# A change to a kernel

A Trainium2 kernel in raw Bass. Each change is traced through the code before it is run; then its result is given, and at the end why.

## The inputs

From the reference program:

~~~python
kernel_name = 'mk_decoder_preln_d2_seqx_r8_fa7af5'
~~~

The reference program's inputs, by name, type and shape:

~~~text
x: float32 [32, 64, 512]
ctx_4096: float32 [32, 64, 512]
mask_1x1xSxS2_ff0: float32 [1, 1, 64, 64]
mask_SxS2_bk0: bool [64, 64]
L0_attn_q_weight: float32 [512, 512]
L0_attn_q_scale: float32 [512]
L0_attn_k_weight: float32 [128, 512]
L0_attn_k_scale: float32 [128]
L0_attn_v_weight: float32 [128, 512]
L0_attn_v_scale: float32 [128]
L0_attn_o_weight: float32 [512, 512]
L0_attn_o_scale: float32 [512]
L0_xattn_Wq: float32 [4096, 512]
L0_xattn_Wk: float32 [1024, 512]
L0_xattn_Wv: float32 [1024, 512]
L0_xattn_Wo: float32 [512, 4096]
L0_xattn_q_norm_w: float32 [128]
L0_xattn_k_norm_w: float32 [128]
L0_ffn_c1_w: float32 [16, 512]
L0_ffn_c2_w: float32 [1792, 16]
L0_ffn_w1: float32 [1792, 512]
L0_ffn_w2t: float32 [1792, 512]
L1_attn_Wqkv: float32 [512, 544]
L1_attn_Wo: float32 [512, 512]
L1_xattn_w_q: float32 [512, 512]
L1_xattn_w_k: float32 [128, 512]
L1_xattn_w_v: float32 [128, 512]
L1_xattn_w_out: float32 [512, 512]
L1_ffn_weight: float32 [512, 512]
L1_ffn_lora_A: float32 [8, 512, 16]
L1_ffn_lora_B: float32 [8, 16, 512]
L1_ffn_gw1: float32 [32, 512]
L1_ffn_gb1: float32 [32]
L1_ffn_ln_gamma: float32 [32]
L1_ffn_ln_beta: float32 [32]
L1_ffn_gw2: float32 [8, 32]
L1_ffn_gb2: float32 [8]
~~~

## The kernel

This version passes the check below. Parts that the changes do not touch are left out, as marked.

~~~python
from contextlib import ExitStack
import numpy as np
import concourse.bass as bass
from concourse import mybir
F32 = mybir.dt.float32
F32R = mybir.dt.float32r
U8 = mybir.dt.uint8
ALU = mybir.AluOpType
ACT = mybir.ActivationFunctionType
AX_X = mybir.AxisListType.X
P = 128
D = 512
KC = D // P
TOK = 2048
TILES = TOK // P
ST = 4
# ... lines 17 to 26 left out
        self.sem, self.base, self.per = sem, base, per
    def at(self, i, k):
        return i * self.per + (self.base + k)
# ... lines 30 to 50 left out
def products(eng, out, pairs):
    steps = []
    for lhs, rhs in pairs:
        if isinstance(lhs, tuple) and isinstance(rhs, tuple):
            steps += [(lhs[0], rhs[0]), (lhs[0], rhs[1]), (lhs[1], rhs[0])]
        elif isinstance(lhs, tuple):
            steps += [(lhs[0], rhs), (lhs[1], rhs)]
        elif isinstance(rhs, tuple):
# ... lines 59 to 64 left out
def x_tile(X, i, t):
    at = i % NST if isinstance(i, int) else i
    return X[:, bass.ds((at * ST + t) * D, D)]
class LayerNorm:
    FIRST = {name: n + 1 for n, name in enumerate(
        ("stat0", "aggr0", "stat1", "aggr1", "inv0", "stat2", "aggr2", "inv1", "stat3", "aggr3", "inv2", "inv3"))}
    def __init__(self, mem, X, ident, eps, wrap=0, width=STOK, xn=None, by_tile=False, groups=NST, kept=None, had=False,
                 small=None, stats=None, on_act=False):
        self.X, self.ident, self.eps, self.wrap = X, ident, eps, wrap
# ... lines 74 to 98 left out
    def vector_first(self, eng, banks):
        def stat(t):
            eng.bn_stats(self.stats[:, t, :], x_tile(self.X, 0, t)).then_inc(self.first_stat.sem, 1)
            eng.wait_ge(self.first_stat.sem, self.first_stat.at(0, self.FIRST[f"stat{t}"]))
            eng.bn_aggr(self.mv[:, t, :], self.stats[:, t, :]).then_inc(self.first_stat.sem, 1)
        def normed(t):
# ... lines 105 to 107 left out
            eng.tensor_scalar(self.xn[:, t, :], x_tile(self.X, 0, t), self.mv[:, t, 0:1],
                              self.rstd[:, t:t + 1], ALU.subtract, ALU.mult).then_inc(self.xn_ready.sem, 1)
# ... lines 110 to 124 left out
    def vector_stat(self, eng, i, t):
        eng.bn_stats(self.stats[:, t, :], x_tile(self.X, i, t)).then_inc(self.stat.sem, 1)
# ... lines 127 to 131 left out
    def vector_inverse(self, eng, i):
        eng.wait_ge(self.sd_ready.sem, self.sd_ready.at(i, 1))
        eng.reciprocal(self.rstd[:, :], self.sd[:, :]).then_inc(self.stat.sem, 1)
        if self.on_act:
            eng.wait_ge(self.stat.sem, self.stat.at(i, 2 * ST + 1))
            eng.scalar_tensor_tensor(self.sd[:, :], self.mv[:, :, 0], -1.0, self.rstd[:, :], ALU.mult, ALU.mult)\
               .then_inc(self.stat.sem, 1)
    def scalar_xn(self, eng, i, t):
# ... lines 140 to 142 left out
        eng.activation(self.xn[:, t, :], x_tile(self.X, i, t), ACT.Identity, bias=self.sd[:, t:t + 1],
                       scale=self.rstd[:, t:t + 1]).then_inc(self.xn_ready.sem, 1)
    def vector_xn(self, eng, i, t):
        if t == 0:
            self.vector_inverse(eng, i)
        self.normed(eng, i, t)
    def normed(self, eng, i, t):
        if t == 0:
            eng.wait_ge(self.stat.sem, self.stat.at(i, self.inverse))
            eng.wait_ge(self.turned.sem, self.turned.before(i))
        eng.tensor_scalar(self.xn[:, t, :], x_tile(self.X, i, t), self.mv[:, t, 0:1],
                          self.rstd[:, t:t + 1], ALU.subtract, ALU.mult).then_inc(self.xn_ready.sem, 1)
    def scalar_sd(self, eng, i):
        eng.wait_ge(self.stat.sem, self.stat.at(i, 2 * ST))
        eng.activation(self.sd[:, :], self.mv[:, :, 1], ACT.Sqrt, bias=self.eps[:, 0:1])\
           .then_inc(self.sd_ready.sem, 1)
    def tensor_turn(self, eng, i, t, bank):
        eng.wait_ge(self.xn_ready.sem, self.xn_ready.at(i, t + 1))
        for k in range(KC):
            last = eng.transpose(bank[:, k * P:(k + 1) * P], self.xn[:, t, k * P:(k + 1) * P],
                                 self.ident[:, :])
        last.then_inc(self.turned.sem, 1)
    def _part(self, a, t):
        return a[:, :, self.off + t * P:self.off + (t + 1) * P]
    def buffers(self, i):
        return self.other if i in self.in_other else (self.hi, self.lo)
    def scalar_hi(self, eng, i, t, bank):
        eng.wait_ge(self.turned.sem, self.turned.at(i, t + 1))
        eng.activation(self._part(self.buffers(i)[0] if self.in_other else self.hi, t), bank[:, :].rearrange("p (k n) -> p k n", k=KC),
                       ACT.Copy).then_inc(self.hi_ready.sem, 1)
    def vector_lo(self, eng, i, t, bank):
        hi, lo = self.buffers(i) if self.in_other else (self.hi, self.lo)
        eng.wait_ge(self.hi_ready.sem, self.hi_ready.at(i, t + 1))
        eng.tensor_tensor(self._part(lo, t), bank[:, :].rearrange("p (k n) -> p k n", k=KC),
                          self._part(hi, t).bitcast(F32), ALU.subtract)\
           .then_inc(self.lo_ready.sem, 1)
    def scalar_wrap(self, eng, i):
        eng.wait_ge(self.hi_ready.sem, self.hi_ready.at(i, 1))
        eng.activation(self.hi[:, :, STOK:], self.hi[:, :, 0:self.wrap].bitcast(F32), ACT.Copy)\
           .then_inc(self.hi_ready.sem, 1)
    def vector_wrap(self, eng, i):
        eng.wait_ge(self.lo_ready.sem, self.lo_ready.at(i, 1))
        eng.tensor_copy(self.lo[:, :, STOK:], self.lo[:, :, 0:self.wrap].bitcast(F32))\
           .then_inc(self.lo_ready.sem, 1)
def small_attention(nc, signals, kinds, X, consts, drams, prefix, early=None, out=None, lead=None):
    ident, eps, ones, headmask = consts["ident"], consts["eps"], consts["ones"], consts["headmask"]
    sign, pair = kinds == ("sign",), kinds == ("alibi", "cross")
    assert sign or pair
    NG = NST * len(kinds)
    kind = [kinds[i // NST] for i in range(NG)]
    NX = NG + (NST if pair else 0)
    NP = 2 * ST
    RING = 8
# ... lines 196 to 201 stand in the diff
        mem = Memory(ctx, nc, prefix, signals)
        parts = 1 if sign else 2
        Wq, Wk, Wv, rk, rq, rv = (lead[name] for name in ("Wq", "Wk", "Wv", "rk", "rq", "rv"))
        if sign:
            Wo, ro = lead["Wo"], lead["ro"]
            xn = mem.sb("xn", [P, ST, D])
        else:
            Wo = [mem.sb(f"Wo{n}", [P, KC, D], F32R) for n in range(parts)]
            ro = mem.sb("o_raw", [P, KC, D])
        if pair:
            cth = mem.sb("ctxT_hi", [P, KC, STOK], F32R)
            ctl = mem.sb("ctxT_lo", [P, KC, STOK], F32R)
            craw = mem.sb("ctxT_raw", [P, 2, STOK])
        qT = mem.sb("qT", [P, 2, KC, STOK])
        Kbd = mem.sb("Kbd", [P, 2, SB, 4, SEQ])
        vT = mem.sb("vT", [P, STOK])
        Vbd = mem.sb("Vbd", [P, 2, SB, 4, 2 * HD])
        T = mem.sb("T", [P, RING, CH, SEQ])
        PT = mem.sb("PT", [P, PTS, 2, 2, P])
        oh = lead["oh"]
        ol = lead["ol"] if pair else mem.sb("oT_lo", [P, 2, KC, P], F32R)
        if pair:
            table = mem.sb("alibi", [P, 2, 2, CH, SEQ])
        mx = mem.sb("row_max", [P, 4, CH])
        rs = mem.sb("row_sum", [P, 2, 2 * CH])
        ri = mem.sb("row_inv", [P, 2, 2, CH])
        if sign:
            ln = LayerNorm(mem, X, ident, eps, by_tile=True, groups=NX, xn=xn, kept=lead["xnT"], stats=consts["stats"])
        else:
            mbias = mem.sb("mask_bias", [P, SEQ])
            mraw = mem.sb("mask_raw", [P, SEQ], U8)
            ln = LayerNorm(mem, X, ident, eps, groups=NX, xn=lead["xn"], kept=lead["xnT"], had=True, stats=consts["stats"], on_act=True)
        if sign:
            scraw = mem.sb("scales_raw", [P, KC + 2])
            scp = mem.sb("scales_mean", [P, KC + 2])
            qs = mem.sb("q_scale", [P, KC])
            osc = mem.sb("o_scale", [P, D])
            sum_q = vT
            ysc = [r[:, :, :].rearrange("p k n -> p (k n)") for r in (rv, rk)]
            unused = mem.sb("unused_root", [P, 1])
            sum_k = mem.sb("k_abs_sum", [P, P])
            sum_v = mem.sb("v_abs_sum", [P, P])
            sum_o = rk[:, :, :].rearrange("p k n -> p (k n)")
# ... lines 245 to 251 stand in the diff
        O = mem.ps("O")
        n_small = 16 * (2 if sign else 4)
        small = mem.sig("small_landed", n_small, 1)
        w_landed = [mem.sig(f"weight_landed_{n}", 16, 1 if sign else 3, 16 if pair and n < 3 else 0) for n in range(4)]
        w_hi = mem.sig("weights_hi", 4 if sign else 27, 1, len(LEAD) if pair else 0)
        w_lo = mem.sig("weights_lo", 0 if sign else 25, 1, len(LEAD) if pair else 0)
        w_lo_v = mem.sig("weights_lo_by_vector", 0 if sign else 2, 1)
        w_abs = mem.sig("weights_abs", 4 if sign else 0, 1)
        w_sum = mem.sig("weights_summed", 2 if sign else 0, 1)
        pre_pe = mem.sig("prologue_pe", 2 if sign else 0, 1)
        if sign:
            x_first = mem.sig("x_landed_first", 16, 1)
            x_second = mem.sig("x_landed_second", 16, 1)
            x_rest = mem.sig("x_landed_rest", 16, 1)
            constants = mem.sig("constants_landed", 32, 1)
            e_landed = mem.sig("early_landed", 16 * 3, 1)
            e_hi, e_lo = mem.sig("early_hi", 3 * KC, 1), mem.sig("early_lo", 3 * KC, 1)
        PRE = 5 if sign else 2
        pre = mem.sig("prologue_vector", PRE, 1)
        pre_pool = mem.sig("prologue_pool", 7 if sign else 1, 1)
        def sig(name, per):
            return mem.sig(name, per, NG)
        k_done, kbd_ready = sig("k_product", 1), sig("kbd_ready", 1)
        q_done, q_ready = sig("q_product", KC), sig("q_ready", KC)
        vt_done, vt_ready = sig("vT_product", 1), sig("vT_ready", 1)
        v_done, v_ready = sig("v_turned", 1), sig("v_ready", 1)
        s_done = mem.sig("scores", ST * NG + 1, 1)
        def scores_made(s):
            return s_done, s_done.at(0, s + 1 if s < 2 else 2 + s // 2)
        s_read = sig("scores_read", 0 if sign else 2 * NP)
        summed = sig("vector_chain", NP)
        inv_ready = sig("inverse_sums", NP)
        norm_ready = sig("probabilities", 2 * NP)
        max_ready = sig("row_max_ready", 2 * NP)
        sub_ready = sig("shifted", 2 * NP)
        exp_ready = sig("exponentials", 2 * NP)
        t_done, pt_ready = sig("probs_turned", 2 * NP), sig("PT_ready", 2 * NP)
        pv_done = sig("values_product", ST)
        oh_ready, ol_ready = sig("oT_hi_ready", ST), sig("oT_lo_ready", ST)
        y_done = sig("y_product", ST)
        y_added = sig("y_added", ST * (2 if sign else 1))
        y_kept = sig("y_kept", ST if sign else 0)
        if pair:
            ctx_landed = mem.sig("ctx_landed", 32)
            cth_ready, ctl_ready = mem.sig("ctx_hi_ready", KC), mem.sig("ctx_lo_ready", KC)
        PK = lambda w: w[:, :, :]
        raws = [(rk, Wk), (rq, Wq), (rv, Wv), (ro, Wo)]
        if sign:
            pieces = {(0, name): (PK(raw), [PK(w[0])], n) for n, (name, (raw, w)) in enumerate(zip("kqvo", raws))}
            piece_order = [(0, name) for name in "kqvo"]
# ... lines 302 to 315 left out
        def weight_slots(s):
            found = [(1, name) for at, name in ((NP * 2 + 3, "k"), (NP * 2 + 4, "q0"), (NP * 2 + 5, "v"), (NP * 2 + 7, "q1"),
                                                (NP * 3 + 1, "q2"), (NP * 3 + 2, "q3"), (NP * 4 + 5, "o0"), (NP * 4 + 5, "o1"),
                                                (NP * 4 + 5, "o2"), (NP * 4 + 5, "o3")) if at == s]
            found += [(2, name) for at, name in ((NP * 6 + 3, "k"), (NP * 6 + 4, "q0"), (NP * 6 + 5, "v"), (NP * 6 + 6, "q1"),
                                                 (NP * 6 + 7, "q2"), (NP * 7, "q3"), (NP * 8 + 6, "o")) if at == s]
# ... lines 322 to 341 left out
        def freed(item):
# ... lines 343 to 358 left out
            return (y_kept if sign else y_added), (y_kept if sign else y_added).at(i, c + 1)
# ... lines 360 to 371 left out
        def stats_slots(i):
            late = {NG + 1: {NP * 7 + 2: (0, 1), NP * 7 + 3: (2, 3)}, NG + 2: {NP * 7 + 7: (0, 1), NP * 8: (2, 3)},
                    NG + 3: {NP * 8 + 3: (0, 1), NP * 8 + 4: (2,), NP * 8 + 5: (3,)}}
            return late[i] if i > NG else {NP * (i - 2) + 3: (0, 1), NP * (i - 2) + 4: (2, 3)}
        def norm_slots(i):
            late = {NG + 1: {NP * 7 + 5: (0, 1), NP * 7 + 6: (2, 3)}, NG + 2: {NP * 8 + 2: (0, 1, 2, 3)},
                    NG + 3: {NP * 8 + 5: (0, 1, 2, 3)}}
            return late[i] if i > NG else {NP * (i - 2) + 6: (0, 1), NP * (i - 2) + 7: (2, 3)}
        def sd_slot(i):
            late = {NG + 1: NP * 7 + 4, NG + 2: NP * 8 + 1, NG + 3: None}
            return late[i] if i > NG else NP * (i - 2) + 5
        def stage_slots(i):
            return {NP * (i - 2) + 6: (0, 1), NP * (i - 2) + 8: (2, 3)}
# ... lines 385 to 395 left out
        def _(eng):
# ... lines 397 to 402 left out
            if sign:
# ... lines 404 to 407 left out
                eng.dma_start(osc[:, :], drams[0]["o_scale"].partition_broadcast(P)).then_inc(small.sem, 16)
# ... lines 409 to 419 left out
                    eng.dma_start(table[half * SEQ:(half + 1) * SEQ, :, :, :, :], drams[0]["alibi"])\
                       .then_inc(small.sem, 16)
                    eng.dma_start(mraw[half * SEQ:(half + 1) * SEQ, :], drams[1]["mask"]).then_inc(small.sem, 16)
                load_weight(0, 3)
                load_context(NST, 0)
                for n, name in enumerate(("k", "q3", "v", "o3")):
                    eng.wait_ge(w_lo.sem, w_lo.at(0, BY_POOL.index((0, name)) + 1))
                    load_weight(1, n)
                for i in range(NST, NG):
                    for half in range(2):
                        if i > NST or half > 0:
                            eng.wait_ge(cth_ready.sem, cth_ready.at(i - NST, 2 * half))
                            eng.wait_ge(ctl_ready.sem, ctl_ready.at(i - NST, 2 * half))
                            load_context(i, half)
                    if i == NST:
                        for n, name in enumerate(("k", "q3", "v")):
                            eng.wait_ge(w_lo.sem, w_lo.at(0, BY_POOL.index((1, name)) + 1))
                            load_weight(2, n)
                    if i == NST + 2:
                        eng.wait_ge(w_lo.sem, w_lo.at(0, BY_POOL.index((1, "o3")) + 1))
                        eng.wait_ge(w_lo_v.sem, w_lo_v.at(0, len(BY_VECTOR)))
                        load_weight(2, 3)
                        experts.load(eng)
                experts.store(eng)
        @block.scalar
        def _(eng):
            def keep(item):
                i, name = item
                if i in ("act", "vec"):
                    if i == "act" and name[:2] == "sd":
                        ln.scalar_sd(eng, int(name[2:]))
                    elif i == "act":
                        experts.scalar_link(eng, name)
                    return
                bank = bank_of[item]
                if name[0] == "x":
                    ln.scalar_hi(eng, i, int(name[1]), bank)
                elif i >= NG:
                    experts.scalar_keep(eng, i - NG, name, bank)
                elif name == "k":
                    eng.wait_ge(k_done.sem, k_done.at(i, 1))
                    for h in range(4):
                        m = headmask[:, h:h + 1]
                        last = eng.activation(Kbd[:, i % 2, :, h, :], bank[:, :].rearrange("p (b s) -> p b s", b=SB),
                                              ACT.Copy, scale=m)
                    last.then_inc(kbd_ready.sem, 1)
                elif name[0] == "q":
                    c = int(name[1])
                    eng.wait_ge(q_done.sem, q_done.at(i, c + 1))
                    if i == 0 and c == 0 and sign:
# ... lines 470 to 476 stand in the diff
                        eng.wait_ge(pre.sem, pre.at(0, PRE))
                    elif i > 0 or t > 1:
                        eng.wait_ge(y_added.sem, y_added.at(*((i, 2 * t - 2) if t > 1 else (i - 1, 2 * (ST + t) - 2))))
                    eng.activation(ysc[t % 2], bank[:, :], ACT.Copy).then_inc(y_kept.sem, 1)
                elif name == "vt":
                    eng.wait_ge(vt_done.sem, vt_done.at(i, 1))
                    eng.activation(vT[:, :], bank[:, :], ACT.Copy).then_inc(vt_ready.sem, 1)
                elif name == "vp":
                    eng.wait_ge(v_done.sem, v_done.at(i, 1))
                    if i == 0:
                        eng.wait_ge(pre_pool.sem, pre_pool.at(0, 1))
                    for e in range(2):
                        rows = slice(e * SEQ, (e + 1) * SEQ)
                        last = eng.activation(Vbd[rows, i % 2, :, :, e * HD:(e + 1) * HD],
                                              bank[rows, :].rearrange("p (b j d) -> p b j d", b=SB, j=4), ACT.Copy)
                    last.then_inc(v_ready.sem, 1)
            def exponent(u):
                eng.wait_ge(sub_ready.sem, sub_ready.at(0, u + 1))
                eng.activation(T[:, u % RING, :, :], T[:, u % RING, :, :], ACT.Exp).then_inc(exp_ready.sem, 1)
            def keep_PT(u):
                eng.wait_ge(t_done.sem, t_done.at(0, u + 1))
                if u >= PTS:
                    eng.wait_ge(pv_done.sem, pv_done.at(0, (u - PTS) // PTS + 1))
                eng.activation(PT[:, u % PTS, :, :, :], TP[:, :].rearrange("p (g c n) -> p g c n", c=2, g=2), ACT.Copy)\
                   .then_inc(pt_ready.sem, 1)
            def keep_o(n):
                i, t = divmod(n, ST)
                eng.wait_ge(pv_done.sem, pv_done.at(0, n + 1))
                if n >= 2:
                    eng.wait_ge(y_done.sem, y_done.at(0, n - 1))
                eng.activation(oh[:, t % 2, :, :], O[:, :].rearrange("p (c n) -> p c n", c=KC), ACT.Copy,
                               scale=scp[:, KC + 1:KC + 2] if sign else 1.0).then_inc(oh_ready.sem, 1)
            def weight_hi(g, name):
                raw, w, n = pieces[g, name]
                eng.wait_ge(w_landed[n].sem, w_landed[n].at(g, 16))
                used = NST * g - 1
                if g > 0 and name == "k":
                    eng.wait_ge(k_done.sem, k_done.at(used, 1))
                elif g > 0 and name == "v":
                    eng.wait_ge(vt_done.sem, vt_done.at(used, 1))
                elif g > 0 and name[0] == "q":
                    eng.wait_ge(q_done.sem, q_done.at(used, int(name[1]) + 1))
                elif g > 0:
                    eng.wait_ge(y_done.sem, y_done.at(used, ST))
                eng.activation(w[0], raw, ACT.Sign if sign else ACT.Copy).then_inc(w_hi.sem, 1)
            def weight_abs(n):
                raw, _ = raws[n]
                eng.wait_ge(w_hi.sem, w_hi.at(0, n + 1))
                eng.activation(PK(raw), PK(raw), ACT.Abs).then_inc(w_abs.sem, 1)
            def stage_context(i, k):
# ... lines 527 to 556 left out
            for s in range(SLOTS):
# ... lines 558 to 577 left out
                if sign and s in EARLY:
                    n = EARLY[s]
# ... lines 580 to 589 left out
                    for k in stage_slots(i).get(s, ()):
                        stage_context(i, k)
            if pair:
                experts.scalar_rest(eng, TP, O)
        @block.gpsimd
        def _(eng):
            def weight_lo(g, name):
                raw, w, _ = pieces[g, name]
                eng.wait_ge(w_hi.sem, w_hi.at(0, PIECE[g, name] + 1))
                eng.tensor_tensor(w[1], raw, w[0].bitcast(F32), ALU.subtract).then_inc(w_lo.sem, 1)
            def stage_context(i, k):
                eng.wait_ge(cth_ready.sem, cth_ready.at(i - NST, k + 1))
                if i > NST:
                    eng.wait_ge(vt_done.sem, vt_done.at(i, 0))
                eng.tensor_tensor(ctl[:, k, :], craw[:, k % 2, :], cth[:, k, :].bitcast(F32), ALU.subtract)\
                   .then_inc(ctl_ready.sem, 1)
            def shift(u):
                eng.wait_ge(max_ready.sem, max_ready.at(0, u + 1))
                row = T[:, u % RING, :, :]
                eng.tensor_tensor(row, row, mx[:, u % 4, :].unsqueeze(2).to_broadcast([P, CH, SEQ]), ALU.subtract)\
                   .then_inc(sub_ready.sem, 1)
            eng.memset(Vbd[:, :, :, :, :], 0.0).then_inc(pre_pool.sem, 1)
            def normalize(u):
                s, r = divmod(u, 2)
                eng.wait_ge(inv_ready.sem, inv_ready.at(0, s + 1))
                row = T[:, u % RING, :, :]
                eng.tensor_tensor(row, row, ri[:, s % 2, r, :].unsqueeze(2).to_broadcast([P, CH, SEQ]), ALU.mult)\
                   .then_inc(norm_ready.sem, 1)
            def add_chunks(n, dst, count):
                raw, _ = raws[n]
                eng.wait_ge(w_abs.sem, w_abs.at(0, n + 1))
                eng.tensor_tensor(dst, raw[:, 0, :], raw[:, 1, :], ALU.add).then_inc(pre_pool.sem, 1)
                eng.tensor_tensor(raw[:, 2, :], raw[:, 2, :], raw[:, 3, :], ALU.add).then_inc(pre_pool.sem, 1)
                eng.wait_ge(pre_pool.sem, pre_pool.at(0, count + 2))
                eng.tensor_tensor(dst, dst, raw[:, 2, :], ALU.add).then_inc(pre_pool.sem, 1)
            if sign:
                add_chunks(1, sum_q[:, :], 1)
                eng.wait_ge(w_sum.sem, w_sum.at(0, 1))
                add_chunks(3, sum_o[:, :], 4)
                def add_y(i, t):
                    yt = ysc[t % 2]
                    if (i, t) == (0, 0):
                        eng.wait_ge(pre.sem, pre.at(0, PRE))
                    eng.wait_ge(y_kept.sem, y_kept.at(i, t + 1))
                    eng.tensor_tensor(yt, yt, osc[:, :], ALU.mult).then_inc(y_added.sem, 1)
                    eng.wait_ge(y_added.sem, y_added.at(i, 2 * t + 1))
                    xt = x_tile(X, i, t)
                    eng.tensor_tensor(xt, xt, yt, ALU.add).then_inc(y_added.sem, 1)
                for s in range(1, SLOTS + 1):
                    if s < LASTP + 1:
# ... lines 640 to 646 stand in the diff
                            ln.normed(eng, i, t)
                    if s - 1 in EARLY:
                        n = EARLY[s - 1]
                        hi, lo, raw = early_of[n]
                        eng.wait_ge(e_hi.sem, e_hi.at(0, n + 1))
                        eng.tensor_tensor(lo, raw, hi.bitcast(F32), ALU.subtract).then_inc(e_lo.sem, 1)
            else:
                for s in range(SLOTS):
                    if s < LASTP:
                        shift(2 * s)
                        shift(2 * s + 1)
                    for item in weight_slots(s - 1):
                        if item not in BY_VECTOR and item[1][0] == "o":
                            weight_lo(*item)
                    if 0 < s < LASTP + 1:
                        normalize(2 * s - 2)
                        normalize(2 * s - 1)
                    if 1 <= s <= KC:
                        weight_lo(0, f"o{s - 1}")
                    for item in weight_slots(s):
                        if item not in BY_VECTOR and item[1][0] != "o":
                            weight_lo(*item)
                    for i in range(NST, NG):
                        for k in stage_slots(i).get(s, ()):
                            stage_context(i, k)
                experts.pool_rest(eng)
        @block.vector
        def _(eng):
            count = [0]
            def step(ins):
                count[0] += 1
                ins.then_inc(pre.sem, 1)
                eng.wait_ge(pre.sem, pre.at(0, count[0]))
            def scores_of(u):
                s, r = divmod(u, 2)
                return S[r][:, :].rearrange("p (g a h s) -> p a g h s", g=2, a=2, s=SEQ)[:, s % 2]
            def by_pair(x):
                return x.rearrange("p (g h) s -> p g h s", g=2)
            def over_keys(x):
                return by_pair(x.unsqueeze(2).to_broadcast([P, CH, SEQ]))
            def take_scores(u):
                s, r = divmod(u, 2)
                made, count = scores_made(s)
                eng.wait_ge(made.sem, count)
                if u >= RING:
                    eng.wait_ge(t_done.sem, t_done.at(0, u - RING + 1))
                extra = table[:, s % 2, r, :, :] if kind[s // NP] == "alibi" else mbias[:, :].unsqueeze(1).to_broadcast([P, CH, SEQ])
                eng.tensor_tensor(by_pair(T[:, u % RING, :, :]), scores_of(u), by_pair(extra), ALU.add).then_inc(s_read.sem, 1)
            def find_max(u):
                eng.wait_ge(s_read.sem, s_read.at(0, u + 1))
                if u >= 4:
                    eng.wait_ge(sub_ready.sem, sub_ready.at(0, u - 3))
                eng.reduce_max(mx[:, u % 4, :], T[:, u % RING, :, :], AX_X).then_inc(max_ready.sem, 1)
            def max_pair(s):
                made, count = scores_made(s)
                eng.wait_ge(made.sem, count)
                for u in (2 * s, 2 * s + 1):
                    eng.reduce_max(mx[:, u % 4, :].rearrange("p (g h) -> p g h", g=2), scores_of(u), AX_X).then_inc(max_ready.sem, 1)
            def shift_pair(s):
                for u in (2 * s, 2 * s + 1):
                    eng.wait_ge(max_ready.sem, max_ready.at(0, u + 1))
                    if u >= RING:
                        eng.wait_ge(t_done.sem, t_done.at(0, u - RING + 1))
                    eng.tensor_tensor(by_pair(T[:, u % RING, :, :]), scores_of(u), over_keys(mx[:, u % 4, :]),
                                      ALU.subtract).then_inc(sub_ready.sem, 1)
            def invert(s):
                at = 2 * s % RING
                eng.wait_ge(exp_ready.sem, exp_ready.at(0, 2 * s + 2))
                eng.reduce_sum(rs[:, s % 2, :], T[:, at:at + 2, :, :].rearrange("p u h s -> p (u h) s"), AX_X)\
                   .then_inc(summed.sem, 1)
                eng.wait_ge(summed.sem, summed.at(0, s + 1))
                if s >= 2:
                    eng.wait_ge(norm_ready.sem, norm_ready.at(0, 2 * s - 2))
                eng.reciprocal(ri[:, s % 2, :, :].rearrange("p u h -> p (u h)"), rs[:, s % 2, :])\
                   .then_inc(inv_ready.sem, 1)
            def low_o(n):
                t = n % ST
                eng.wait_ge(oh_ready.sem, oh_ready.at(0, n + 1))
                src = O[:, :].rearrange("p (c n) -> p c n", c=KC)
                if sign:
                    eng.scalar_tensor_tensor(ol[:, t % 2, :, :], src, scp[:, KC + 1:KC + 2],
                                             oh[:, t % 2, :, :].bitcast(F32), ALU.mult, ALU.subtract)\
                       .then_inc(ol_ready.sem, 1)
                else:
                    eng.tensor_tensor(ol[:, t % 2, :, :], src, oh[:, t % 2, :, :].bitcast(F32), ALU.subtract)\
                       .then_inc(ol_ready.sem, 1)
            def take(item):
                i, name = item
                if i in ("act", "vec"):
                    if i == "vec":
                        experts.vector_link(eng, name)
                    return
                bank = bank_of[item]
                if i >= NG and name[0] != "x":
                    experts.vector_take(eng, i - NG, name, bank)
                elif name == "o_scale":
                    eng.wait_ge(pre_pe.sem, pre_pe.at(0, 2))
                    step(eng.tensor_scalar(ysc[0], bank[:, :], 1.0 / D, 1e-8, ALU.mult, ALU.max))
                    step(eng.tensor_tensor(osc[:, :], osc[:, :], ysc[0], ALU.mult))
                elif name[0] == "x":
# ... lines 747 to 756 stand in the diff
                eng.reduce_sum(dst[:, :], PK(raw).rearrange("p k n -> p n k"), AX_X).then_inc(w_sum.sem, 1)
            def weight_lo(item):
                raw, w, _ = pieces[item]
                eng.wait_ge(w_hi.sem, w_hi.at(0, PIECE[item] + 1))
                eng.tensor_tensor(w[1], raw, w[0].bitcast(F32), ALU.subtract).then_inc(w_lo_v.sem, 1)
            def next_stats(i):
                for t in range(ST):
                    ln.vector_stat(eng, i, t)
                ln.vector_var(eng, i)
            if sign:
                eng.wait_ge(x_first.sem, x_first.at(0, 16))
            if sign:
                ln.vector_first(eng, [bank_of[0, f"x{t}"] for t in range(ST)])
                weight_sum(0, sum_k)
                eng.wait_ge(x_second.sem, x_second.at(0, 16))
            next_stats(1)
            if sign:
                weight_sum(2, sum_v)
                eng.wait_ge(pre_pe.sem, pre_pe.at(0, 1))
                eng.wait_ge(small.sem, small.at(0, n_small))
                step(eng.tensor_scalar(scp[:, :], O[:, 0:KC + 2], 1.0 / D, 1e-8, ALU.mult, ALU.max))
                step(eng.tensor_tensor(scp[:, :], scp[:, :], scraw[:, :], ALU.mult))
                step(eng.tensor_scalar(qs[:, :], scp[:, 0:KC], scp[:, KC:KC + 1], HD ** -0.5, ALU.mult, ALU.mult))
            for t in range(ST):
                ln.vector_xn(eng, 1, t)
            if pair:
                eng.wait_ge(small.sem, small.at(0, n_small))
            for s in range(SLOTS):
                if s > 0:
                    for item in filled(s - 1, 1):
                        if item not in taken_early(s - 1, 1):
                            take(item)
                for i in range(2, NG + 1 if pair else 0):
                    if 0 in norm_slots(i).get(s, ()):
                        ln.vector_inverse(eng, i)
                if s < LASTP:
                    if sign:
                        max_pair(s)
                    else:
                        take_scores(2 * s)
                        take_scores(2 * s + 1)
                if s < LASTP:
                    if sign:
                        shift_pair(s)
                    else:
                        find_max(2 * s)
                        find_max(2 * s + 1)
                for item in weight_slots(s - 1):
                    if item in BY_VECTOR:
                        weight_lo(item)
# ... lines 807 to 817 left out
                if pair and s == NP + 3:
                    step(eng.tensor_copy(mbias[:, :], mraw[:, :]))
                    step(eng.tensor_scalar(mbias[:, :], mbias[:, :], 1.0, float(np.finfo(np.float32).max),
                                           ALU.subtract, ALU.mult))
                for i in range(2, NX):
                    for t in stats_slots(i).get(s, ()):
                        if sign and i == 2 and t == 0:
                            eng.wait_ge(x_rest.sem, x_rest.at(0, 16))
                        if i >= NST:
                            eng.wait_ge(y_added.sem, y_added.at(i - NST, t + 1))
# ... lines 828 to 830 left out
                    for t in norm_slots(i).get(s, ()):
                        if sign and t == 0:
                            ln.vector_inverse(eng, i)
                        elif not sign and i > NG:
# ... lines 835 to 841 left out
        def _(eng):
# ... lines 843 to 851 left out
            def make(item):
# ... lines 853 to 859 left out
                elif bank_no[item] >= len(G):
# ... lines 861 to 864 left out
                elif name[0] == "x":
                    ln.tensor_turn(eng, i, int(name[1]), bank)
                elif i >= NG:
# ... lines 868 to 870 left out
                elif name == "k":
# ... lines 872 to 882 left out
                elif name[0] == "q":
# ... lines 884 to 892 left out
                elif name == "vt":
# ... lines 894 to 898 left out
                elif name == "vp":
# ... lines 900 to 907 left out
                else:
# ... lines 909 to 913 left out
                    products(eng, bank[:, :], [((oh[:, t % 2, k, :], ol[:, t % 2, k, :]),
                                                part(Wo, lambda w: w[:, k, :])) for k in range(KC)])\
                        .then_inc(y_done.sem, 1)
            def scores(s):
                i, p = divmod(s, NP)
# ... lines 919 to 997 left out
def attention_plan(groups, experts):
    n = 2 * ST
    plan = []
    for i in range(groups + 1):
# ... lines 1002 to 1009 left out
        elif j < groups:
# ... lines 1011 to 1033 left out
        at, y = n * groups, groups - 1
# ... lines 1035 to 1056 left out
def sparse_ffn(nc, signals, X, consts, a, lead, nexts):
# ... lines 1058 to 1060 left out
    with ExitStack() as ctx:
# ... lines 1062 to 1074 left out
        I = [mem.ps(f"I{n}") for n in range(2)]
# ... lines 1076 to 1125 left out
        y_added = mem.sig("y_added", ST)
# ... lines 1127 to 1195 left out
        def _(eng):
            def ranked(i, u):
                eng.wait_ge(eq_ready.sem, eq_ready.at(i, u + 1))
                e = E1[:, u % 3, :, :]
                eng.tensor_tensor(e, e, rank[:, :].unsqueeze(1).to_broadcast([P, QB, BLK]), ALU.mult)\
# ... lines 1201 to 1216 left out
        def _(eng):
# ... lines 1218 to 1221 left out
            def add_last_y(i, at):
                eng.wait_ge(o_done.sem, o_done.before(i))
                xt = x_tile(X, at, ST - 1)
                eng.tensor_tensor(xt, xt, Y[(ST - 1) % 2][:, :], ALU.add).then_inc(y_added.sem, 1)
            def vector_pass(i, more, fresh, before):
# ... lines 1227 to 1233 left out
                for s in range(NU + 3):
# ... lines 1235 to 1245 left out
                    if 0 <= u < NU:
# ... lines 1247 to 1259 left out
                        eng.scalar_tensor_tensor(HM[:, t % 2, q * QW:(q + 1) * QW], H[u % 2][:, 0:QW], 0.0,
                                                 e.rearrange("p b s -> p (b s)"), ALU.max, ALU.mult)\
# ... lines 1262 to 1281 left out
                    if s - 8 == NQ * t and 0 <= t < ST - 1:
                        eng.wait_ge(o_done.sem, o_done.at(i, NQ * (t + 1)))
                        xt = x_tile(X, i, t)
                        eng.tensor_tensor(xt, xt, Y[t % 2][:, :], ALU.add).then_inc(y_added.sem, 1)
# ... lines 1286 to 1295 left out
        def second(eng, i, u, inside=None):
# ... lines 1297 to 1299 left out
            if q == 0:
                if t >= 2:
                    eng.wait_ge(y_added.sem, y_added.at(i, t - 1))
                else:
                    eng.wait_ge(y_added.sem, y_added.before(i))
# ... lines 1305 to 1386 left out
class Experts:
# ... lines 1388 to 1390 left out
        self.X, self.a, self.out, self.ln = X, a, out, ln
# ... lines 1392 to 1395 left out
        at = {"landing": 0, "work": 0}
# ... lines 1397 to 1468 left out
    def x_part(self, m, k, at=slice(0, STOK)):
        hi, lo = self.ln.buffers(NGX + m)
        return hi[:, k, at], lo[:, k, at]
    def make(self, eng, m, name, bank):
# ... lines 1473 to 1478 left out
        elif name == "ga":
            products(eng, bank[0:GW, :], [((self.GATE[0][:, k, :], self.GATE[1][:, k, :]), self.x_part(m, k))
                                          for k in range(KC)]).then_inc(self.r_done.sem, 1)
        elif name == "gb":
# ... lines 1483 to 1489 left out
        elif name == "gt":
            self.gate_turn(eng, 0, bank)
        elif name == "gp":
# ... lines 1493 to 1509 left out
    def scalar_keep(self, eng, m, name, bank):
# ... lines 1511 to 1513 left out
        elif name == "ga":
# ... lines 1515 to 1518 left out
        elif name == "gt":
# ... lines 1520 to 1540 left out
    def vector_take(self, eng, m, name, bank):
        if name == "gb":
            eng.wait_ge(self.h_done.sem, self.h_done.at(m, 1))
            eng.tensor_tensor(self.h[:, m * ST:(m + 1) * ST, :], bank[:, 0:ST * GW].rearrange("p (t g) -> p t g", g=GW),
                              self.params[:, 0, :].unsqueeze(1).to_broadcast([P, ST, GW]), ALU.add)\
# ... lines 1546 to 1549 left out
        elif name == "gp":
            self.choose(eng, 0, bank)
        elif name[0] == "m":
            t = int(name[1])
            eng.wait_ge(self.m_done.sem, self.m_done.at(m, t + 1))
            xt = x_tile(self.X, m, t)
            eng.tensor_tensor(xt, xt, bank[:, :], ALU.add).then_inc(self.m_added.sem, 1)
    def over(self, x, b, n):
        return x.unsqueeze(2).to_broadcast([P, self.width(b), n])
    def center(self, eng, b):
# ... lines 1560 to 1563 left out
        self.step(eng, eng.tensor_scalar(m1, m1, 1.0 / GW, None, ALU.mult))
        self.step(eng, eng.tensor_tensor(x, x, self.over(m1, b, GW), ALU.subtract))
    def vector_link(self, eng, name):
# ... lines 1567 to 1572 left out
        else:
# ... lines 1574 to 1577 left out
            self.step(eng, eng.tensor_tensor(x, x, self.over(self.rstd[:, 0:n], b, GW), ALU.mult))
            self.step(eng, eng.tensor_tensor(x, x, par(1), ALU.mult))
            self.step(eng, eng.tensor_tensor(x, x, par(2), ALU.add))
            self.step(eng, eng.tensor_scalar(x, x, 0.0, None, ALU.max))
    def choose(self, eng, b, bank):
# ... lines 1583 to 1587 left out
        self.step(eng, eng.tensor_tensor(g, bank[:, 0:n * NE].rearrange("p (t n) -> p t n", n=NE),
                                         self.gb2.unsqueeze(1).to_broadcast([P, n, NE]), ALU.add))
        for k, (src, pick) in enumerate(((g, first), (g2, second))):
            best = self.best[:, k, 0:n]
            if k:
                self.step(eng, eng.scalar_tensor_tensor(g2, first, -3.0e38, g, ALU.mult, ALU.add))
            self.step(eng, eng.reduce_max(best, src, AX_X))
            self.step(eng, eng.tensor_tensor(z, src, self.over(best, b, NE), ALU.is_equal))
            self.step(eng, eng.tensor_tensor(z, z, ranks, ALU.mult))
# ... lines 1597 to 1632 left out
    def vector_rest(self, eng, TP, O, banks):
# ... lines 1634 to 1636 left out
        self.step(eng, eng.tensor_scalar(p[:, 0, :], e, 1.0, None, ALU.add))
        self.step(eng, eng.reciprocal(p[:, 0, :], p[:, 0, :]))
        self.step(eng, eng.tensor_tensor(p[:, 1, :], e, p[:, 0, :], ALU.mult))
        for k in range(2):
            pick = self.oh[:, k, :, :]
            last = eng.tensor_tensor(pick, pick, p[:, k, :].unsqueeze(2).to_broadcast([P, TILES, NE]), ALU.mult)
# ... lines 1643 to 1649 left out
        for k in range(2):
            pick = self.oh[:, k, :, :]
            eng.tensor_tensor(pick, pick, self.allowed[:, k, :].unsqueeze(1).to_broadcast([P, TILES, NE]), ALU.mult)\
               .then_inc(fin.sem, 1)
        eng.wait_ge(fin.sem, fin.at(0, 3))
        eng.tensor_tensor(self.wt, self.oh[:, 0, :, :], self.oh[:, 1, :, :], ALU.add).then_inc(fin.sem, 1)
        def weigh(n):
# ... lines 1657 to 1659 left out
            eng.tensor_tensor(self.tw[:, n, :], self.tmp[:, m, :], (TP, O)[n % 2][:, :], ALU.mult).then_inc(self.tw_ready.sem, 1)
        weigh(0)
        weigh(1)
        for n, m in enumerate(self.ORDER):
            for t in range(ST):
# ... lines 1665 to 1669 left out
                xt = x_tile(self.X, m, t)
                eng.tensor_tensor(xt, xt, self.lora_bank(n, t, banks), ALU.add).then_inc(self.z_added.sem, 1)
    def lora_bank(self, n, t, banks):
        return banks[2 + t] if n == 0 else banks[((n - 1) * ST + t) % 6]
    def tensor_rest(self, eng, TP, O, banks, free, weights_ready):
# ... lines 1675 to 1700 left out
        def lora(n):
            eng.wait_ge(self.th_ready.sem, self.th_ready.at(n, 1))
            for t in range(ST):
# ... lines 1704 to 1707 left out
                elif q >= ST + 2:
# ... lines 1709 to 1722 left out
NG = 8
# ... lines 1724 to 1727 left out
def cross_attention(nc, signals, X, consts, a, early, room, lead):
# ... lines 1729 to 1737 left out
    YT = (2, 3, 0, 1)
    AFTER = {1: (0, 0), 2: (0, 1), 3: (0, 2), 4: (0, 3), 5: (1, 0), 6: (1, 1), 7: (1, 2)}
    LAST_X = (1, 3)
    with ExitStack() as ctx:
# ... lines 1742 to 1802 left out
        y_done, y_added = sig("y_product", 2 * ST), sig("y_added", 2 * ST)
# ... lines 1804 to 1828 left out
        def _(eng):
# ... lines 1830 to 1840 left out
            for j in range(PASSES):
# ... lines 1842 to 1848 left out
                if j == LAST:
# ... lines 1850 to 1852 left out
                    for n in (0, 1, 3, 4, 2, 5):
                        if n == 2:
                            eng.wait_ge(pv_done.sem, pv_done.at(j, U))
                        elif n >= 3:
# ... lines 1857 to 1861 left out
                elif gg == 0 and jp + 1 < PASSES // 2:
# ... lines 1863 to 1871 left out
        def _(eng):
# ... lines 1873 to 1905 left out
            for j in range(PASSES):
# ... lines 1907 to 1922 left out
                def keep_oT(n):
                    eng.wait_ge(pv_done.sem, pv_done.at(j, TURN[n]))
                    if n >= NU:
                        eng.wait_ge(y_done.sem, y_done.at(j, 2 * (TURN[n] - NU)))
# ... lines 1927 to 1968 left out
                eng.wait_ge(y_done.sem, y_done.before(j))
# ... lines 1970 to 2002 left out
        def _(eng):
# ... lines 2004 to 2010 left out
            for j in range(PASSES):
                jp, gg = divmod(j, 2)
                def bias(n):
                    eng.wait_ge(s_read.sem, s_read.at(j, n + 1))
                    eng.tensor_tensor(T[:, n, :, :], T[:, n, :, :],
                                      mask[:, :].unsqueeze(1).to_broadcast([P, ROWS, SEQ]), ALU.add)\
                       .then_inc(biased.sem, 1)
                def normalize(n):
                    eng.wait_ge(inv_ready.sem, inv_ready.at(j, n + 1))
                    eng.tensor_tensor(T[:, n, :, :], T[:, n, :, :],
                                      ri[:, n, :].unsqueeze(2).to_broadcast([P, ROWS, SEQ]), ALU.mult)\
# ... lines 2022 to 2050 left out
        def _(eng):
            def square_k(jp, m):
                junk = PT[:, m % 2, 0:2, :]
                eng.wait_ge(kr_ready.sem, kr_ready.at(jp, m + 1))
                eng.tensor_tensor(junk, Kn[:, 2 * m:2 * m + 2, :], Kn[:, 2 * m:2 * m + 2, :], ALU.mult)\
# ... lines 2056 to 2058 left out
            def norm_k(jp, st):
# ... lines 2060 to 2063 left out
                eng.tensor_tensor(Kn[:, at, :], Kn[:, at, :], kinv[:, at].unsqueeze(2).to_broadcast([P, KV, P]),
                                  ALU.mult).then_inc(kn_ready.sem, 1)
# ... lines 2066 to 2075 left out
            for j in range(PASSES):
# ... lines 2077 to 2088 left out
                def take_scores(n):
# ... lines 2090 to 2093 left out
                    eng.tensor_tensor(T[:, n, :, :], S[u][:, :].rearrange("p (r s) -> p r s", s=SEQ),
                                      scale.unsqueeze(2).to_broadcast([P, ROWS, SEQ]), ALU.mult)\
# ... lines 2096 to 2111 left out
                def add_y(m):
                    eng.wait_ge(y_done.sem, y_done.at(j, m + 1))
                    if m == 0:
                        eng.wait_ge(y_added.sem, y_added.before(j))
                    xt = x_tile(X, hf * 2 + m // ST, YT[m % ST])
                    eng.tensor_tensor(xt, xt, TP[m % 2][:, :], ALU.add).then_inc(y_added.sem, 1)
                if g == 0:
                    x_stats(hf, 0)
                    x_normed(hf, 0)
                    if hf == 0:
                        eng.wait_ge(small.sem, small.at(0, 16 * 4))
                        eng.tensor_tensor(norms[:, 2:3], norms[:, 0:1], norms[:, 1:2], ALU.mult).then_inc(pre.sem, 1)
                        eng.wait_ge(pre.sem, pre.at(0, 1))
                        eng.tensor_scalar(norms[:, 2:3], norms[:, 2:3], float(P) ** -0.5, None, ALU.mult)\
# ... lines 2126 to 2146 left out
                elif gg == 0:
# ... lines 2148 to 2194 left out
        def _(eng):
# ... lines 2196 to 2216 left out
            for j in range(PASSES):
                hf, g = divmod(j, NG)
                jp, gg = divmod(j, 2)
                def head(st, h):
                    if h == 0:
                        if st == 0 and j > 0:
                            eng.wait_ge(y_added.sem, y_added.at(j - 1, 2 * ST - 1))
                    elif h == 3:
# ... lines 2225 to 2275 left out
                def values(n):
# ... lines 2277 to 2281 left out
                    elif n == 0:
# ... lines 2283 to 2294 left out
                def output(m):
# ... lines 2296 to 2301 left out
                    else:
                        eng.wait_ge(y_added.sem, y_added.at(j, m - 1))
# ... lines 2304 to 2312 left out
                    last.then_inc(y_done.sem, 1)
                eng.wait_ge(ol_ready.sem, ol_ready.before(j))
                if gg == 0:
# ... lines 2316 to 2320 left out
                    for m in range(KV):
                        kv_product(jp, m)
                        if g == 0 and m == 1:
                            eng.wait_ge(y_added.sem, y_added.before(j))
# ... lines 2325 to 2338 left out
                eng.wait_ge(y_added.sem, y_added.before(j))
# ... lines 2340 to 2431 left out
SIGNALS = (
    "y_kept",
# ... lines 2434 to 2497 left out
    "y_added",
# ... lines 2499 to 2590 left out
def decoder(nc, a, out):
    with ExitStack() as ctx:
# ... lines 2593 to 2595 left out
        X = sb("X", [P, TILES * D])
# ... lines 2597 to 2680 left out
~~~

## The check

Each version is built for the chip and then run in the instruction-level simulator with its race detector on. The run must end, and the outputs must be finite and agree with the reference within bounds. A version can fail by a data race, a semaphore race, a deadlock, NaN or inf, wrong values, a read of memory that it has not written, or a refusal by the build. The simulator fills memory that was never written with NaN and refuses most reads of bytes that still belong to an earlier tile.

## Change 1, to the kernel above

~~~diff
--- before.py
+++ after.py
@@ -196,6 +196,7 @@
     LAG = 3
     PTS = 4
     LASTP = NP * NG
+    LAST_Y = (NG - 1, ST - 1)
     plan = attention_plan(NG, pair)
     SLOTS = len(plan)
     with ExitStack() as ctx:
@@ -245,7 +246,7 @@
             early_of = [(early[0][:, k, st * STOK:(st + 1) * STOK], early[1][:, k, st * STOK:(st + 1) * STOK], raw[:, k, :])
                         for st, raw in ((0, rq), (1, ro)) for k in range(KC)]
             early_of += [(early[2][0][:, k, :], early[2][1][:, k, :], rq[:, k, :]) for k in range(KC)]
-            EARLY = {2 * NP + n: n for n in range(3 * KC)}
+            EARLY = {NP - 2 + n: n for n in range(3 * KC)}
         S = [mem.ps2(f"S{n}") for n in range(2)]
         G = [mem.ps(f"G{n}") for n in range(2)]
         TP = mem.ps("TP")
@@ -470,7 +471,7 @@
                         eng.wait_ge(pre.sem, pre.at(0, 3))
                     eng.activation(qT[:, i % 2, c, :], bank[:, :], ACT.Copy,
                                    scale=qs[:, c:c + 1] if sign else HD ** -0.5).then_inc(q_ready.sem, 1)
-                elif name[0] == "y" and sign:
+                elif name[0] == "y" and sign and (i, int(name[1])) != LAST_Y:
                     t = int(name[1])
                     eng.wait_ge(y_done.sem, y_done.at(i, t + 1))
                     if (i, t) == (0, 0):
@@ -640,7 +641,7 @@
                         normalize(2 * s - 2)
                         normalize(2 * s - 1)
                     for i, name in plan[s - 1][1] + (plan[s][0] if s < SLOTS else []):
-                        if name[0] == "y":
+                        if name[0] == "y" and (i, int(name[1])) != LAST_Y:
                             add_y(i, int(name[1]))
                     for i in range(2, NG):
                         for t in norm_slots(i).get(s, ()):
@@ -747,10 +748,16 @@
                     ln.vector_lo(eng, i, int(name[1]), bank)
                 elif name[0] == "y":
                     t = int(name[1])
+                    xt = x_tile(X, i, t)
                     if not sign:
                         eng.wait_ge(y_done.sem, y_done.at(i, t + 1))
-                        xt = x_tile(X, i, t)
                         eng.tensor_tensor(xt, xt, bank[:, :], ALU.add).then_inc(y_added.sem, 1)
+                    elif (i, t) == LAST_Y:
+                        eng.wait_ge(y_added.sem, y_added.at(i, 2 * t - 2))
+                        eng.wait_ge(y_done.sem, y_done.at(i, t + 1))
+                        eng.tensor_tensor(ysc[t % 2], bank[:, :], osc[:, :], ALU.mult).then_inc(y_kept.sem, 1)
+                        eng.wait_ge(y_kept.sem, y_kept.at(i, t + 1))
+                        eng.tensor_tensor(xt, xt, ysc[t % 2], ALU.add).then_inc(y_added.sem, 2)
             def weight_sum(n, dst):
                 raw, _ = raws[n]
                 eng.wait_ge(w_abs.sem, w_abs.at(0, n + 1))
~~~

### Trace

1. The hunks in the diff's order.
   - Hunk 1 adds `LAST_Y = (NG - 1, ST - 1)`. For sign, NG = 8 and ST = 4, so it is (7, 3).
   - Hunk 2 moves `EARLY` from slots 16..27 to 6..17. It touches `rq`, `ro`, the `early` buffers, `e_landed`, `e_hi` and `e_lo`.
   - Hunk 3 makes ScalarE skip the keep of y(7,3). It touches `ysc[1]` (`rk`), `y_kept` and `y_done`.
   - Hunk 4 makes GpSimd skip `add_y(7, 3)`. It touches `X`, `ysc[1]`, `osc` and `y_added`.
   - Hunk 5 gives VectorE both operations of y(7,3): a multiply out of PSUM into `ysc[1]`, `y_kept` +1, an add into `X`, and `y_added` +2.

2. `LAST_Y` in the pair call. NG is again 8 there, so the pair is also (7, 3). ScalarE's branch still requires `sign`. The GpSimd filter lies in `if sign:`. VectorE tests `not sign` first. The pair call therefore keeps its old y path, and moving `xt = x_tile(X, i, t)` upward issues no instruction.

3. Does `EARLY` at slot 6 drop or misnumber an operation?
   - NP = 8, so n = 0 falls at s = 6, n = 4 at s = 10 and n = 11 at s = 17. GpSimd does n at s = 7 + n, hence 7..18.
   - There are at least LASTP = 64 slots, so all 12 run and `e_hi`, `e_lo` count to 12 in order.
   - `e_lo` waits for `e_hi.at(0, n + 1)`. The root halves come through `rq` and `ro`, which `add_chunks(1, ...)` and `add_chunks(3, ...)` finish with before GpSimd's slot loop.
   - `ysc` uses `rv` and `rk`, not these two.
   - The waits in front of the early DMAs and ScalarE's lines at `n = EARLY[s]` are left out, so the full lifetime of `rq`, `ro` and the destinations cannot be closed here. The printed lines show no fault.

4. Operands of the new VectorE multiply: `bank[:, :]` in PSUM, `osc[:, :]` in SBUF, output `ysc[1]` in SBUF, all [128, 512] fp32. One PSUM tensor input is allowed, as the Trainium skill's PSUM page limits VectorE to at most one. The add has two SBUF inputs starting at partition 0, so the different-quadrant condition does not arise. `osc` was written by VectorE with `step`, which waits for completion.

5. Is `ysc[1]` free when the multiply writes it? Its last user is `add_y(7, 1)`, whose second operation brings `y_added` to at(7, 4). With per = 8 and base b, at(7, 4) = b + 60. The new `eng.wait_ge(y_added.sem, y_added.at(i, 2 * t - 2))` is exactly that count, and before (7,3) GpSimd does (7,0), (7,1), (7,2) in order. VectorE's own second operation waits `y_kept.at(7, 4)` after its multiply, so its read-after-write is given a semaphore. Whether that semaphore identifies the multiply needs the next step.

6. Totals. `y_kept` gets 31 increments from ScalarE and one from VectorE: 32, as before. `y_added` gets 2 × 31 = 62 from GpSimd and 2 from VectorE: 64, as before. No count is lost, so final waits can be reached. The question is whether increments from two engines arrive in the intended order.

7. `y_kept` order. VectorE's 32nd increment should follow ScalarE's 31st, that of y(7,2). VectorE waits `y_done` at 32 and `y_added` at b + 60. The second proves only that the keeps of t = 0 and t = 1 ended. The first follows PE's y(7,3), which reads `oh` from `keep_o(31)` on ScalarE. If ScalarE issues the keep of y(7,2) before `keep_o(31)`, its strict FIFO queue supplies an order. That position rests on the left-out plan tail and slot loop. Left open.

8. `y_added` order. GpSimd for (7, 2), t = 2:
   - `eng.wait_ge(y_kept.sem, y_kept.at(i, t + 1))`;
   - multiply on `ysc[0]`, taking `y_added` from b + 60 to b + 61;
   - `eng.wait_ge(y_added.sem, y_added.at(i, 2 * t + 1))`, which is at(7, 5) = b + 61;
   - add into `X`, to b + 62.

   VectorE for (7, 3) starts once `y_added` is b + 60, and its last add does `then_inc(y_added.sem, 2)`. The value b + 60 is reached before either operation of (7, 2). Can the +2 land while GpSimd is still in its (7, 2) multiply?

9. A hidden order through PE would close this: y(7,3) would have to depend on GpSimd's (7, 2) work. PE needs `oh`, `ol`, `Wo` and a bank.
   - `oh` comes from ScalarE and `ol` from VectorE.
   - A bank last holding a y is freed by `y_kept` for sign, not by `y_added`.
   - GpSimd's contribution to group 7 is `norm_ready` from `normalize`. The last pair, units 126 and 127, is issued at s = 64, before the y loop of that same trip.
   - Probabilities of t = 2 end with score slot 61, normalized at GpSimd's s = 62. With the transposes, the `PT` copies and LAG = 3 behind that, y(7,2) belongs to about slot 64 or later. Its `add_y` then stands after the last `normalize` in GpSimd's program.

   So `norm_ready` gives PE no knowledge of GpSimd's (7, 2) operations. `EARLY` work on GpSimd ended at trip 18 and `norm_slots` of groups below 8 end by slot 47.

10. VectorE's remaining wait, `y_kept.at(7, 4)`, is met by ScalarE's keeps and VectorE's own multiply. GpSimd never increments `y_kept`. No printed wait therefore puts VectorE's +2 behind GpSimd's increments to b + 61 and b + 62.

11. Consequence with numbers. `y_added` = b + 60; GpSimd is multiplying `ysc[0]`; VectorE finishes its add and posts b + 62. GpSimd's wait for b + 61 is now met by VectorE rather than by the multiply it stands for. The Trainium skill's GPSIMD page says consecutive Pool instructions are no barrier between the cores, and that a completion semaphore is what a dependency waits on; here that semaphore no longer identifies its producer. A wait for b + 62 later has the same ambiguity.

12. Other effects. The `X` tiles of (7,2) and (7,3) are different slices, and `ysc[0]` and `ysc[1]` are different buffers, so the VectorE and GpSimd data do not overlap directly. No wait lost its producer, so a deadlock is not indicated. The fault is one of semaphore identity.

13. Weighing. The `EARLY` shift shows no fault in the printed lines, and the operands are legal. The ambiguous wait is `y_added.at(7, 5)` on GpSimd, which GpSimd's +1 or VectorE's unordered +2 can meet; a second, less certain one is `y_kept.at(7, 3)`. Wrong values would need an unlucky schedule, while a semaphore check sees the missing order regardless. The forecast is a semaphore race on `y_added` at the last y tile of the sign attention.

Verdict before the run: it fails with a semaphore race (chance of passing: 8 in 100).

### Result

The version failed with a semaphore race.

~~~text
SemaphoreRace: DVE (I-1633) increments semaphore 165:y_added from 31 to 33 and is not ordered after Pool (I-1034)'s wait for it >= 30, which can be met by Pool (I-1032) (incremented it to 30) and also by this update: on hardware the wait may pass after either.
~~~

## Trying a fix

Steps 8 to 11 found it: VectorE's `then_inc(y_added.sem, 2)`, 31 to 33, is unordered after Pool's wait for 30, `y_added.at(7, 5)`. VectorE must wait for `y_added.at(7, 6)`; placed before its multiply, that also orders `y_kept` after Pool's wait for `y_kept.at(7, 3)`.

~~~diff
--- before.py
+++ after.py
@@ -754,5 +754,5 @@
                         eng.tensor_tensor(xt, xt, bank[:, :], ALU.add).then_inc(y_added.sem, 1)
                     elif (i, t) == LAST_Y:
-                        eng.wait_ge(y_added.sem, y_added.at(i, 2 * t - 2))
+                        eng.wait_ge(y_added.sem, y_added.at(i, 2 * t))
                         eng.wait_ge(y_done.sem, y_done.at(i, t + 1))
                         eng.tensor_tensor(ysc[t % 2], bank[:, :], osc[:, :], ALU.mult).then_inc(y_kept.sem, 1)
~~~

Only the final add of Pool's (7, 2) reaches `y_added.at(7, 6)`, and that add follows both of Pool's waits. Both VectorE increments then have one order, and the totals stay 32 and 64. The added risk is a cycle if Pool's (7, 2) needed later VectorE work; the printed lines show none, though the plan's tail is left out. The moved `EARLY` slots could hide a second fault, but passing is likely. Chance of passing: 88 in 100.

The patched version passed the check.

The pass confirms that waiting for the final add of y(3,2) cures the fault in the simulator; the patched version was not run on a chip. It gives up the overlap of VectorE's multiply with GpSimd's work there. The try names "`y_added.at(7, 5)`", but sign has NG = 4: the waits are (3, 5), (3, 6) and (3, 3), the totals 16 and 32, not "32 and 64". The try's "must" is also too strict for the reported wait: a +2 ordered after the multiply's increment, which reaches `y_added.at(3, 5)`, would already meet the rule there. That smaller wait was not run, and later waits are left out.

## Why change 1 failed

An increment that a >= wait does not count but that could also meet it must be ordered after that wait, or after the increments that it counts; this is the rule behind the message. Before the change every sign increment of `y_added` came from GpSimd in program order, and `LAST_Y` moved the last two to VectorE.

On a chip the harm is unclear: the multiply and the add use the same partitions, while the Trainium skill's warning concerns different cores, and later `y_added` waits are left out.

The trace in hindsight. The forecast was right. Step 8 decided it by setting the +2 beside GpSimd's wait for the multiply of the third y tile of the last group, and steps 9 and 10 found no wait that orders them. Step 1 is false in taking NG = 8 for sign: `NG = NST * len(kinds)` gives 4 there, since `X` holds 16 tiles in groups of ST = 4, and 8 only for the pair call. The sign numbers built on it in steps 3 and 5 to 13 are therefore wrong: the tiles are (3,2) and (3,3), LASTP is 32, the counts b + 60 to b + 62 are b + 28 to b + 30, and the totals are 16 for `y_kept` and 32 for `y_added`. The argument about order does not depend on them.

The pass, which keeps the shifted `EARLY`, settles step 3's doubt for the simulator. Step 7's doubt about `y_kept` is settled for the patched version: its wait for the final add of y(3,2) also follows GpSimd's wait for ScalarE's keep of that tile. Steps 3 and 7 rested on left-out lines, and step 9's "about slot 64 or later" was an estimate of the unprinted plan, which with NG = 4 becomes about slot 32 or later.

To carry over. When one item of a counted series moves to another engine that increments the same semaphore, check that its increment is ordered after every earlier wait on that count which it could meet, or after the increments which that wait counts; matching totals are not enough.
